# A change to a kernel

A Trainium2 kernel in raw Bass. Each change is traced through the code before it is run; then its result is given, and at the end why.

## The inputs

From the reference program:

~~~python
kernel_name = 'mk_gnn_preln_d2_gnn_r8_d6ea26'
~~~

The reference program's inputs, by name, type and shape:

~~~text
x: float32 [12500, 96]
src: int32 [400000]
dst: int32 [400000]
edge_attr_32: float32 [400000, 32]
edge_weight: float32 [400000]
L0_gnn_mW1: float32 [128, 96]
L0_gnn_mb1: float32 [96]
L0_gnn_mW2: float32 [96, 96]
L0_gnn_mb2: float32 [96]
L0_gnn_gW1: float32 [128, 96]
L0_gnn_gb1: float32 [96]
L0_gnn_gW2: float32 [96, 1]
L0_gnn_gb2: float32 [1]
L0_gnn_uW1: float32 [192, 96]
L0_gnn_ub1: float32 [96]
L0_gnn_uW2: float32 [96, 96]
L0_gnn_ub2: float32 [96]
L0_gnn_ln_g: float32 [96]
L0_gnn_ln_b: float32 [96]
L1_gnn_W0: float32 [96, 96]
L1_gnn_b0: float32 [96]
L1_gnn_W1: float32 [96, 96]
L1_gnn_b1: float32 [96]
L1_gnn_Wr0: float32 [96, 96]
L1_gnn_br0: float32 [96]
L1_gnn_Wr1: float32 [96, 96]
L1_gnn_br1: float32 [96]
~~~

## The kernel

This version passes the check below. Parts that the changes do not touch are left out, as marked.

~~~python
import contextlib
import concourse.bass as bass
import concourse.mybir as mybir
from concourse.alu_op_type import AluOpType as ALU
F32 = mybir.dt.float32
I32 = mybir.dt.int32
BF16 = mybir.dt.bfloat16
F16 = mybir.dt.float16
ACT = mybir.ActivationFunctionType
AX = mybir.AxisListType
N = 12500
E = 400000
D = 96
ED = 32
P = 128
EPS = 1e-5
TILES_PER_CHUNK = 7
CHUNK = P * TILES_PER_CHUNK
# ... lines 19 to 22 left out
GROUP = 8
# ... lines 24 to 37 left out
H2 = 2 * D
# ... lines 39 to 45 left out
PAD_GROUPS = -(-(EDGES - E) // (P * GROUP))
QUAD_SPARED = [min(QUAD - 1, max(0, PAD_TILES - QUAD * s)) for s in range(QUADS_PER_ITER)]
GROUP_SPARED = [min(GROUP - 1, max(0, PAD_TILES - GROUP * b)) for b in range(GROUPS_PER_ITER)]
HALF = CHUNK // 2
HALVES = 2 * CHUNKS
# ... lines 51 to 71 stand in the diff
HALF_BLOCKS = BLOCKS // 2
HALF_Z = HALF_BLOCKS * FAN
Z_PAD = HALF_Z + 1
SLOTS = 4
# ... lines 76 to 84 stand in the diff
PASSES = 2 * (N // WINDOW + 1)
NEVER = 1.0e6
# ... lines 87 to 94 stand in the diff
PREP_STEPS = (18, 6, 8)
ALL_PREP = sum(PREP_STEPS)
UPD_ROWS = D + 3
# ... lines 98 to 119 left out
def build(nc, io):
    ctx = contextlib.ExitStack()
    with ctx:
        def sb(name, shape, dt=F32):
            return ctx.enter_context(nc.sbuf_tensor(name, shape, dt))
        def ps(name, columns):
            return ctx.enter_context(nc.psum_tensor(name, [P, columns], F32))
        def sem(name):
            return ctx.enter_context(nc.semaphore(name))
        def dram(name, shape):
            return nc.dram_tensor(name, shape, F32).ap()
        def sb_in(phase, name, shape, dt=F32):
            return phase.enter_context(nc.sbuf_tensor(name, shape, dt))
        src_table = dram("src_table", [CHUNKS, P, TILES_PER_CHUNK * H2])
        conv_table = [dram(f"conv_table{l}", [CHUNKS, P, CF]) for l in range(2)]
        h_src = dram("h_src", [CHUNKS, P, CF])
        x1_keep = dram("x1_keep", [CHUNKS, P, CF])
        dinv_rows = dram("dinv_rows", [CHUNKS, P, TILES_PER_CHUNK])
# ... lines 138 to 144 stand in the diff
        src_rows = src_table.rearrange("c p (k f) -> (c p k) f", f=H2)
        conv_rows = [t.rearrange("c p (k f) -> (c p k) f", f=D) for t in conv_table]
        acc = sb("acc", [P, ACC])
        with contextlib.ExitStack() as edges_phase:
            rel = sb_in(edges_phase, "rel", [P, TILES])
            weight = sb_in(edges_phase, "weight", [P, TILES])
            attr = [sb_in(edges_phase, f"attr{b}", [P, 2 * P]) for b in range(GROUPS_PER_ITER)]
            w_attr = sb_in(edges_phase, "w_attr", [P, QUAD * H2])
            lim_g = sb_in(edges_phase, "lim_g", [GB, 8, 4])
            diag = sb_in(edges_phase, "diag", [GB, 5, GB])
            msg_w2_t = sb_in(edges_phase, "msg_w2_t", [D, D + 1])
            upd_bottom = sb_in(edges_phase, "upd_bottom", [D, D])
        table_sb = sb("table_sb", [P, BLOCKS * D])
        with contextlib.ExitStack() as source_phase:
            s_c0 = sb_in(source_phase, "s_c0", [P, TILES_PER_CHUNK * H2])
            w_src = sb_in(source_phase, "w_src", [D + 1, H2])
            centring = sb_in(source_phase, "centring", [D, D])
        with contextlib.ExitStack() as edges_phase:
            prod = sb_in(edges_phase, "prod", [P, QUAD, D])
            msg = [sb_in(edges_phase, f"msg{b}", [P, QUAD, ACC_ROWS]) for b in range(2)]
            hot = [sb_in(edges_phase, f"hot{b}", [P, QUAD, WINDOW]) for b in range(2)]
# ... lines 166 to 172 stand in the diff
            rows_more = sb_in(conv_phase, "rows_more", [P, GROUP * D])
        with contextlib.ExitStack() as edges_phase:
            side_res = sb_in(edges_phase, "side_res", [P, 5, SIDE_TILES])
            with contextlib.ExitStack() as prep_phase:
                never = sb_in(prep_phase, "never", [P, MASKED])
                prep_i = [sb_in(prep_phase, f"prep_i{i}", [P, SLICE], I32) for i in range(3)]
                prep_b = [sb_in(prep_phase, f"prep_b{i}", [P, SLICE], BF16) for i in range(2)]
                prep = [sb_in(prep_phase, f"prep{i}", [P, SLICE]) for i in range(12)]
                prep_rel = sb_in(prep_phase, "prep_rel", [P, SLICE])
            blocks = [sb_in(edges_phase, f"blocks{h}", [P, BLOCKS, QUAD_FANS]) for h in range(2)]
            y_s = [sb_in(edges_phase, f"one_hot_src{i}", [P, 4, P], BF16) for i in range(SLOTS)]
            z_s = [sb_in(edges_phase, f"one_hot_dst{i}", [P, 2 * Z_PAD], BF16) for i in range(SLOTS)]
        with contextlib.ExitStack() as node_phase:
            t_c = sb_in(node_phase, "t_c", [P, CHUNK])
            m_c = sb_in(node_phase, "m_c", [P, CF])
            buf_q = sb_in(node_phase, "buf_q", [P, CF])
# ... lines 189 to 195 stand in the diff
        base_f = sb("base_f", [P, GROUPS])
        base_i = sb("base_i", [1, GROUPS], I32)
        first_base = sb("first_base", [P, GROUPS])
# ... lines 199 to 205 left out
        side_ok = sb("side_ok", [P, SLICES])
# ... lines 207 to 225 left out
        conv_w = [sb(f"conv_w{l}", [D, H2]) for l in range(2)]
        conv_b = [sb(f"conv_b{l}", [D, 1]) for l in range(2)]
        mix_b = [sb(f"mix_b{l}", [D, 1]) for l in range(2)]
        mix_b_half = [sb(f"mix_b_half{l}", [D, 1]) for l in range(2)]
# ... lines 230 to 246 left out
        mix_s, dinv_c = buf_h[0][0:D, 0:HALF], buf_h[0][0:D, HALF:CHUNK]
        mix_a, mix_c = buf_b[0][0:D, 0:HALF], buf_b[0][0:D, HALF:CHUNK]
        tab_c = s_c0[:, 0:CF]
        src_ids = [sb(f"src_ids{b}", [P, GROUP], I32) for b in range(GROUPS_PER_ITER)]
        hid = [hid_all[:, QUAD * H2 * s:QUAD * H2 * (s + 1)].rearrange("p (t f) -> p t f", f=H2)
               for s in range(QUADS_PER_ITER)]
        logit = [sb(f"logit{b}", [P, QUAD]) for b in range(2)]
# ... lines 254 to 261 stand in the diff
        conv_s = [[t.rearrange("p (t w) -> p t w", w=WINDOW) for t in step] for step in hots_of]
        streams = hid_all[:, STEP_GROUPS * GROUP * D:]
        conv_ids = [streams[:, STEP_TILES * j:STEP_TILES * (j + 1)].bitcast(I32) for j in range(2)]
# ... lines 265 to 270 stand in the diff
        lim = setup_edges[:, TILES:TILES + 2 * GROUPS].rearrange("p (m g) -> p m g", m=2)
        span = sb("span", [GB, 2])
        top = sb("top", [P, 2])
        top_i = sb("top_i", [P, 2], I32)
        pa = ps("pa", 1024)
        pb = ps("pb", 1024)
        sg = [ps("sg0", 512), ps("sg1", 512)]
        bd = ps("bd", 1024)
        px, const = bd[:, 0:512], bd[:, 512:1024]
# ... lines 280 to 287 stand in the diff
        s_pool_const = sem("pool_const")
        s_setup = sem("setup_steps")
        s_setup_pe = sem("setup_pe")
# ... lines 291 to 360 left out
        cv = [{k: sem(f"conv{l}_{k}") for k in
               ("hot", "weighted", "seg", "acc", "shift",
                "base", "eaten", "out", "added")} for l in range(2)]
        s_conv_ids = [sem(f"conv_ids{j}_in") for j in range(2)]
        s_conv_edges = [sem(f"conv_edges{j}_in") for j in range(2)]
# ... lines 366 to 372 stand in the diff
        s_final = sem("out_steps")
        s_out = sem("out_stored")
        block = ctx.enter_context(nc.Block())
# ... lines 376 to 381 left out
        def chunk(t, c):
            return t[bass.ds(c, 1), :, :].rearrange("o p f -> (o p) f")
# ... lines 384 to 407 left out
        def over_chunks(eng, body, begin=0):
# ... lines 409 to 425 left out
        def wait_apart(eng, semaphore, value):
            eng.wait_ge(semaphore, value)
            if not isinstance(value, int):
                eng.sem_inc(s_passed, 1)
# ... lines 430 to 435 left out
        def edge_pass(eng, rounds, iteration, round_end=None, parts=None, round_start=None, alone=0):
            with eng.Fori(0, rounds) as r:
                n0 = eng.snap(r * ITERS)
                o0 = eng.snap(r * OCTETS)
                if round_start:
                    round_start(r)
                iteration(0, n0, True, False, None)
                with eng.Fori(0, SLICES) as c:
                    done = eng.snap(r * SLICES + c)
                    for i in range(SLICE_ITERS):
                        if parts and parts[i]:
# ... lines 447 to 452 stand in the diff
                    it = eng.snap(o + BUILD_FROM)
                    iteration(it, n0 + it, False, False, (o, eng.snap(o0 + o)))
                iteration(ITERS - 1, n0 + (ITERS - 1), False, True, (OCTETS - 1, o0 + (OCTETS - 1)))
                if round_end:
                    round_end(r)
        def load_passes(eng):
            eng.wait_ge(s_passes, 1)
            return eng.value_load(passes_i[0:1, 0:1], min_val=1, max_val=PASSES)
        def conv_pass(p, l, passes):
            return p if l == 0 else passes + p
        def group_of(k, slot):
            return k * STEP_GROUPS - LEAD_SKIP + slot
# ... lines 465 to 483 left out
        def _(sp):
# ... lines 485 to 496 left out
            for t in range(QUAD):
                sp.dma_start(w_attr[ED * t:ED * (t + 1), H2 * t:H2 * (t + 1)], io["w_attr"]).then_inc(s_weights, 16)
# ... lines 499 to 510 left out
                if not is_at(c, 0, 1):
                    table(c - 2, p)
            over_chunks(sp, source)
            table(CHUNKS - 2, CHUNKS % 2)
# ... lines 515 to 521 stand in the diff
            def edges(it, n, first, last, build):
                for b in range(GROUPS_PER_ITER):
                    if not first:
                        for s in (2 * b, 2 * b + 1):
                            wait_apart(sp, s_gath[s], gathered(it - 1, QUAD, QUAD_SPARED[s]))
                    sp.dma_start(src_ids[b][:, :], chunk(io["src"], it * 2 + b)).then_inc(s_ids[b], 16)
                    if not first:
                        sp.wait_ge(s_attr_mm, QUADS_PER_ITER * (n - 1) + 2 * b + 2)
                    sp.dma_start(attr[b][:, :], chunk(io["attr"], it * 2 + b)).then_inc(s_attr[b], 16)
# ... lines 531 to 535 left out
            def load_side_edges(c, done):
                cols = bass.ds(MAIN_TILES + c * SLICE, SLICE)
                sp.dma_start(prep_i[0][:, :], io["src_side"][:, bass.ds(c * SLICE, SLICE)]).then_inc(s_prep_in, 16)
                sp.dma_start(prep_i[1][:, :], io["dst"][:, cols]).then_inc(s_prep_in, 16)
                sp.dma_start(prep_i[2][:, :], io["dst"][0:1, cols].partition_broadcast(P)).then_inc(s_prep_in, 16)
            def keep_side_rel(c, done):
                wait_apart(sp, s_prep, done * ALL_PREP + ALL_PREP)
# ... lines 543 to 554 left out
            sp.sem_inc(s_built, BUILT_CREDIT)
            sp.sem_inc(s_evac, EVAC_CREDIT)
# ... lines 557 to 591 left out
            for l in range(2):
# ... lines 593 to 596 left out
                def load_edges(j, k, late, skip=0):
                    tile0, width = GROUP * group_of(k, skip), GROUP * (STEP_GROUPS - skip)
                    sp.dma_start(conv_rel[j][:, GROUP * skip:],
                                 rel_keep[:, bass.ds(late * MAIN_TILES + tile0, width)]).then_inc(s_conv_edges[j], 16)
                    sp.dma_start(conv_wt[j][:, GROUP * skip:],
                                 io["weight"][:, bass.ds(late * SIDE_TILES + tile0, width)]).then_inc(s_conv_edges[j], 16)
                def load_step_after(j, m, k, n0, late, s=cv[l]):
                    for slot in slots_of(k):
                        wait_apart(sp, s_rows[j][slot], rows_gathered(m, j, slot))
                    load_ids(j, k + 2, late)
                    wait_apart(sp, s["weighted"], n0 + group_of(k, STEP_GROUPS))
                    load_edges(j, k + 2, late)
                def load_base(u, s=cv[l]):
                    sp.dma_start(side_base, io["dst"][0:1, bass.ds(MAIN_TILES + u * SIDE, SIDE)]).then_inc(s["base"], 16)
                def load_mix_half(h, s=mx, l=l):
                    sp.dma_start(feat_half[:, :], half_chunk(feat_keep[l], h)).then_inc(s["in"], 16)
                    sp.dma_start(dinv_c, dinv_halves[bass.ds(h, 1), :].partition_broadcast(D)).then_inc(s["in"], 16)
                def store_mix_half(h, s=mx, l=l):
                    sp.dma_start(half_chunk(mix_scale[l], h), mix_s).then_inc(s["out"], 16)
                    sp.dma_start(half_chunk(mix_add[l], h), mix_a).then_inc(s["out"], 16)
# ... lines 617 to 632 stand in the diff
                sp.sem_inc(cv[l]["eaten"], EATEN_CREDIT)
                sp.sem_inc(cv[l]["out"], OUT_CREDIT)
                if l == 0:
                    sp.sem_inc(mx["done"], 1)
                    sp.sem_inc(mx["out"], 32)
# ... lines 638 to 640 left out
                with sp.Fori(0, passes) as p:
                    wait_apart(sp, s_round[l + 1], p + 1)
                    late = sp.value_load(late_i[0:1, bass.ds(p, 1)], min_val=0, max_val=1)
                    n0, u0 = sp.snap(p * MAIN_GROUPS), sp.snap(p * UNITS)
                    h0 = sp.snap(conv_pass(p, l, passes) * HALVES)
                    for k in range(2):
                        load_ids(k, k, late, LEAD_SKIP if k == 0 else 0)
# ... lines 648 to 656 stand in the diff
                wait_apart(sp, cv[l]["eaten"], passes * (UNITS * PIECES) + EATEN_CREDIT)
                wait_apart(sp, cv[l]["seg"], passes * MAIN_GROUPS + SEG_CREDIT)
                def load_mix(c, p, s=cb[l], l=l):
                    sp.dma_start(in_halves(scale_c[p]), whole_chunk(mix_scale[l], c)).then_inc(s[f"in{p}"], 16)
                    sp.dma_start(in_halves(add_c[p]), whole_chunk(mix_add[l], c)).then_inc(s[f"in{p}"], 16)
                def store_kept(c, p):
                    sp.wait_ge(cb[0]["kept"], c + 1)
# ... lines 664 to 667 left out
                def combine(c, p, pair, l=l):
                    sp.wait_ge(cb[l]["steps"], COMB_STEPS * c + COMB_STEPS)
# ... lines 670 to 692 left out
        def _(pool):
# ... lines 694 to 764 left out
            for l in range(2):
                pool.wait_ge(tb[l]["out"], 16 * CHUNKS)
                if l == 1:
                    pool.wait_ge(cb[0]["kept"], CHUNKS)
                def gather_group(n, j, slot, spared, s=cv[l], l=l):
                    wait_apart(pool, s["seg"], n + (SEG_CREDIT - 2 * STEP_GROUPS + 1))
                    for t in range(spared, GROUP):
                        col = GROUP * slot + t
                        pool.indirect_dma_start(
                            out=conv_g[j][slot][:, t, :], out_offset=None, in_=conv_rows[l],
                            in_offset=bass.IndirectOffsetOnAxis(ap=conv_ids[j][:, col:col + 1], axis=0),
                        ).then_inc(s_rows[j][slot], 16)
                def gather_step(k, j, m, n0, c0):
                    wait_apart(pool, s_conv_ids[j], c0 * (16 * STEPS_OF[j]) + m * 16 + 16)
                    for slot in slots_of(k):
# ... lines 780 to 787 stand in the diff
                    for k in range(LEAD_STEPS):
                        gather_step(k, k % 2, k // 2, n0, c0)
                    with pool.Fori(0, UNITS) as u:
                        conv_unit(u, n0, c0)
                    wait_apart(pool, cv[l]["acc"], n0 + (MAIN_GROUPS + ACC_CREDIT))
                    every = [(j, slot) for j in range(2) for slot in range(STEP_GROUPS)]
                    gathers_back(pool, [s_rows[j][slot] for j, slot in every],
                                 [rows_gathered(STEPS_OF[j] - 1, j, slot) for j, slot in every], s_round[l + 1])
                if l == 0:
                    with pool.Fori(0, CHUNKS) as c:
                        pool.wait_ge(cb[0]["steps"], COMB_STEPS * c + COMB_READ)
                        pool.tensor_copy(columns(acc, c, D), zero[0:D, :].to_broadcast([D, CHUNK])).then_inc(s_acc0[2], 1)
        @block.tensor
        def _(pe):
# ... lines 802 to 847 left out
            def build_block(t, nb):
                y, z = y_s[t % SLOTS], z_s[t % SLOTS]
                pe.wait_ge(s_yz, nb * OCTET + (t + 1))
                pe.wait_ge(s_evac, nb * OCTET + (t + EVAC_CREDIT))
# ... lines 852 to 877 left out
            def edges_end(r):
                pe.wait_ge(s_acc, r * GROUPS + GROUPS)
                pe.wait_ge(s_evac, r * SIDE_TILES + (SIDE_TILES + EVAC_CREDIT))
# ... lines 881 to 921 left out
            for l in range(2):
                pe.wait_ge(tb[l]["scaled"], 2 * CHUNKS)
                def segment(k, j, m, slot, n0, s=cv[l]):
                    if slot == 0 and not (isinstance(k, int) and k < 2):
                        pe.wait_ge(s["acc"], n0 + group_of(k - 1, ACC_CREDIT))
                    pe.wait_ge(s_rows[j][slot], rows_gathered(m, j, slot))
                    pe.wait_ge(s["weighted"], n0 + group_of(k, slot + 1))
                    for t in range(GROUP):
                        op = nc.tensor.matmul(sg[j][0:D, WINDOW * slot:WINDOW * (slot + 1)], conv_g[j][slot][:, t, :],
                                              conv_s[j][slot][:, t, :], start=(t == 0), stop=(t == GROUP - 1))
# ... lines 932 to 978 stand in the diff
                        table_rows(c, p, 1)
                    else:
                        pe.wait_ge(cb[1]["steps"], COMB_STEPS * c + COMB_STEPS)
# ... lines 982 to 987 left out
        def _(act):
# ... lines 989 to 991 left out
            nc.scalar.activation(gate_b2_half[:, :], gate_b2[:, :], ACT.Copy, scale=0.5).then_inc(s_bias, 1)
            act.wait_ge(s_setup_pe, 1)
            nc.scalar.activation(msg_upd[:, :], px[0:D + 1, 400:400 + D], ACT.Copy).then_inc(s_bias, 1)
            for l in range(2):
                nc.scalar.activation(mix_b_half[l][:, :], mix_b[l][:, :], ACT.Copy, scale=0.5).then_inc(s_bias, 1)
            act.wait_ge(s_bias, 5)
            def copy_transposed(c, p, pair, semaphore, kept):
                for k0, k1 in ((0, 4), (4, TILES_PER_CHUNK)):
                    nc.scalar.activation(h_t[p][0:D, P * k0:P * k1], pa[0:D, P * k0:P * k1], ACT.Copy).then_inc(semaphore, 1)
                after(act, kept[p], 16 * pair)
                for k0, k1 in ((0, 4), (4, TILES_PER_CHUNK)):
                    nc.scalar.activation(by_tile(feat_c[p][:, :])[:, k0:k1, :],
                                         pa[0:D, P * k0:P * k1].rearrange("r (k p) -> r k p", p=P),
                                         ACT.Copy).then_inc(semaphore, 1)
            def evacuate(c, p, pair):
# ... lines 1007 to 1010 left out
                for i, (out, bank) in enumerate(copies):
                    act.wait_ge(s_src_mm, SRC_COPIES * c + i + 1)
                    nc.scalar.activation(out, bank, ACT.Copy).then_inc(s_src_ev, 1)
# ... lines 1014 to 1028 left out
            def tanh(n, s, free):
# ... lines 1030 to 1032 left out
                nc.scalar.activation(gate_t[s % 2][:, :], logit[s % 2][:, :], ACT.Tanh,
                                     bias=gate_b2_half[:, 0:1], scale=0.5).then_inc(s_tanh, 1)
# ... lines 1035 to 1040 left out
            def keep_block(t, nb):
# ... lines 1042 to 1044 left out
                act.wait_ge(s_built, nb * OCTET + (t + 1 + BUILT_CREDIT))
                nc.scalar.activation(
                    blocks[h][:, :, FAN * t4:FAN * (t4 + 1)].rearrange("p (h b) d -> p h b d", h=2),
                    bd[:, :].rearrange("p (h z) -> p h z", h=2)[:, :, 0:HALF_Z].rearrange(
                        "p h (b d) -> p h b d", d=FAN), ACT.Copy).then_inc(s_evac, 1)
# ... lines 1050 to 1079 left out
            def prepared(c, done):
                act.wait_ge(s_prep, done * ALL_PREP + sum(PREP_STEPS))
                act.wait_ge(s_prep_out, done * 16 + 32)
# ... lines 1083 to 1085 left out
            def hidden(c):
                act.wait_ge(s_up_u, c + 1)
                after(act, s_up_mm, c)
                for i in range(2):
                    nc.scalar.activation(u_t[0:D, HALF * i:HALF * (i + 1)], pb[0:D, 512 * i:512 * i + HALF],
                                         ACT.Gelu, bias=upd_b1[:, 0:1]).then_inc(s_up_g, 1)
                nc.scalar.activation(u_t[GATE_ROW:ACC_ROWS, :], acc[GATE_ROW:ACC_ROWS, bass.ds(c * CHUNK, CHUNK)],
                                     ACT.Copy).then_inc(s_up_g, 1)
# ... lines 1094 to 1109 left out
            for l in range(2):
                act.wait_ge(tb[l]["scaled"], 2 * CHUNKS)
                if l == 0:
                    for h in range(2):
                        act.wait_ge(s_block_out[h], rounds * (32 * OCTETS) + 32)
                        act.wait_ge(s_feat_new[h], 16 * (CHUNKS // 2))
# ... lines 1116 to 1149 stand in the diff
                        after(act, tb[1]["mm"], c - 1)
                        after(act, s_kept_out[p], 16 * pair)
                        nc.scalar.activation(h_t[p][0:D, :], pre_c[p], ACT.Relu).then_inc(cb[0]["kept"], 1)
                    over_chunks(act, keep)
        @block.vector
        def _(dve):
# ... lines 1156 to 1270 left out
            def add(it, n, s):
                i = QUADS_PER_ITER * n + s
                dve.wait_ge(s_gath[s], gathered(it, QUAD, QUAD_SPARED[s]))
# ... lines 1274 to 1286 left out
            def gate(it, n, s, free):
# ... lines 1288 to 1296 left out
            def pick_sides(o, nb):
                v.tensor_copy(side_now[:, :, :], side_res[:, :, bass.ds(o * OCTET, OCTET)]).then_inc(s_pick, 1)
            def spread_sides(s, nb):
# ... lines 1300 to 1302 left out
                dve.wait_ge(s_built, nb * OCTET + (t0 + 2 + BUILT_CREDIT - SLOTS))
# ... lines 1304 to 1348 left out
            def side_sources(c, done):
# ... lines 1350 to 1352 left out
                dve.wait_ge(s_prep_in, done * 48 + 48)
                dve.wait_ge(s_prep_out, done * 16 + 16)
# ... lines 1355 to 1438 left out
            dve.wait_ge(s_prep_out, rounds * (16 * SLICES) + 16)
# ... lines 1440 to 1512 left out
            for l in range(2):
# ... lines 1514 to 1517 left out
                def spread_group(n, j, slot, s=cv[l]):
                    dve.wait_ge(s["seg"], n + (SEG_CREDIT - 2 * STEP_GROUPS + 1))
# ... lines 1520 to 1527 left out
                def spread_step(k, j, m, slot, n0, c0):
                    if slot == slots_of(k)[0]:
                        dve.wait_ge(s_conv_edges[j], c0 * (32 * STEPS_OF[j]) + m * 32 + 32)
                    spread_group(n0 + group_of(k, slot), j, slot)
                def add_group(k, j, slot, n0, late, chained, s=cv[l]):
                    g = group_of(k, slot)
                    start = dve.value_load(base_i[0:1, bass.ds(late * LATE_GROUPS + g, 1)], min_val=0, max_val=NODES)
                    window = acc[0:D, bass.ds(start, WINDOW)]
                    dve.wait_ge(s["acc"], n0 + g + ACC_CREDIT)
                    after(dve, s_chain, chained)
                    dve.wait_ge(s["seg"], n0 + group_of(k, STEP_GROUPS) + SEG_CREDIT)
                    v.tensor_tensor(window, window, sg[j][0:D, WINDOW * slot:WINDOW * (slot + 1)],
                                    ALU.add).then_inc(s["acc"], 1)
                def add_side(t0, t1, nu, groups, s=cv[l]):
                    if t0 == 0:
                        dve.sem_clear(s_chain)
                    wait_apart(dve, s["base"], nu * 16 + 16)
                    _, starts = nc.values_load_multi_w_load_instructions(
                        side_base[0:1, t0:t1], engines=[mybir.EngineType.DVE], min_val=0, max_val=N - 1,
                        skip_runtime_bounds_check_because="they are destinations of edges, and so nodes")
                    dve.wait_ge(s["out"], nu + (1 + OUT_CREDIT))
                    dve.wait_ge(s["acc"], groups + ACC_CREDIT)
                    for t, start in zip(range(t0, t1), starts):
                        window = acc[0:D, bass.ds(start, FAN)]
                        after(dve, s_chain, t)
                        v.tensor_tensor(window, window, side_out[:, FAN * t:FAN * (t + 1)], ALU.add).then_inc(s_chain, 1)
                    if t1 == SIDE:
                        dve.wait_ge(s_chain, SIDE)
                        dve.sem_inc(s["added"], 1)
                def mix(h, hn, s=mx, l=l):
                    do = Steps(dve, s["steps"], hn * MIX_STEPS)
# ... lines 1559 to 1565 stand in the diff
                    do.wait()
                    do.did(v.tensor_tensor(mix_a, mix_a, dinv_c, ALU.mult))
                    do.did(v.tensor_tensor(mix_s, mix_c, dinv_c, ALU.mult))
                    do.wait()
                    do.did(v.scalar_tensor_tensor(out=mix_a, in0=mix_a, scalar=conv_b[l][:, 0:1], in1=own,
                                                  op0=ALU.add, op1=ALU.subtract))
                    do.wait()
                    do.did(v.tensor_tensor(mix_a, mix_a, mix_c, ALU.mult))
                    do.wait()
                    assert do.n == MIX_STEPS
                    v.tensor_tensor(mix_a, mix_a, own, ALU.add).then_inc(s["done"], 1)
# ... lines 1577 to 1592 stand in the diff
                                  pass_f[:, bass.ds(p, 1)])
                    n0, u0 = dve.snap(p * MAIN_GROUPS), dve.snap(p * UNITS)
                    h0 = dve.snap(conv_pass(p, l, passes) * HALVES)
                    c0 = dve.snap(conv_pass(p, l, passes))
                    wait_apart(dve, s_round[l + 1], p + 1)
                    for k in range(-1, LEAD_STEPS):
                        for slot in slots_of(k + 1):
                            spread_step(k + 1, (k + 1) % 2, (k + 1) // 2, slot, n0, c0)
# ... lines 1601 to 1609 stand in the diff
                        add_group(STEPS - 1, (STEPS - 1) % 2, slot, n0, late, SIDE)
                    for t in range(0, SIDE, ADD_PART):
                        add_side(t, t + ADD_PART, u0 + (UNITS - 1), n0 + MAIN_GROUPS)
# ... lines 1613 to 1621 left out
                    do = Steps(dve, s["steps"], COMB_STEPS * c)
# ... lines 1623 to 1642 left out
                if l == 0:
                    scale_table(CHUNKS - 1, 1)
                    dve.wait_ge(cb[0]["kept"], CHUNKS)
# ... lines 1646 to 1698 left out
~~~

## The check

Each version is built for the chip and then run in the instruction-level simulator with its race detector on. The run must end, and the outputs must be finite and agree with the reference within bounds. A version can fail by a data race, a semaphore race, a deadlock, NaN or inf, wrong values, a read of memory that it has not written, or a refusal by the build. The simulator fills memory that was never written with NaN and refuses most reads of bytes that still belong to an earlier tile.

## Change 1, to the kernel above

~~~diff
--- before.py
+++ after.py
@@ -51,21 +51,22 @@
 BLOCKS = CHUNKS * TILES_PER_CHUNK
 FAN = 7
 OCTET = 8
-UNIT_QUADS = 10
+UNIT_QUADS = 18
 SIDE = QUAD * UNIT_QUADS
-UNITS = 35
+UNITS = 18
 SIDE_TILES = SIDE * UNITS
 SIDE_QUADS = SIDE_TILES // QUAD
 OCTETS = SIDE_TILES // OCTET
 MAIN_TILES = TILES - SIDE_TILES
 STEP_GROUPS = 3
 STEP_TILES = STEP_GROUPS * GROUP
-UNIT_GROUPS = 2 * STEP_GROUPS
+UNIT_STEPS = 4
+UNIT_GROUPS = UNIT_STEPS * STEP_GROUPS
 MAIN_GROUPS = MAIN_TILES // GROUP
 LEAD_GROUPS = MAIN_GROUPS - UNITS * UNIT_GROUPS
 LEAD_STEPS = -(-LEAD_GROUPS // STEP_GROUPS)
 LEAD_SKIP = LEAD_STEPS * STEP_GROUPS - LEAD_GROUPS
-STEPS = LEAD_STEPS + 2 * UNITS
+STEPS = LEAD_STEPS + UNIT_STEPS * UNITS
 STEPS_OF = [(STEPS + 1) // 2, STEPS // 2]
 FANS = SIDE * FAN
 QUAD_FANS = QUAD * FAN
@@ -76,9 +77,15 @@
 PIECES = 14
 PIECE_BLOCKS = BLOCKS // PIECES
 PIECE_Z = PIECE_BLOCKS * QUAD_FANS
-RING = 7
-SEGMENT_AFTER = (1, 3, 6, 8, 10, 13)
-ADD_PARTS = 4
+HALF_PIECES = PIECES // 2
+RING = 4
+RING_TURNS = 2 * PIECES // RING
+MIX_UNITS = HALVES // 2
+MIX_AFTER = (2, 8)
+MIX_STEPS_AT = (1, 3)
+TANH_AFTER = (6, 12)
+SEGMENT_AFTER = tuple(-(-(m + 1) * PIECES // UNIT_GROUPS) - 1 for m in range(UNIT_GROUPS))
+ADD_PARTS = 6
 ADD_PART = SIDE // ADD_PARTS
 LATE_GROUPS = SIDE_TILES // GROUP
 MASKED = MAIN_TILES - SIDE_TILES
@@ -87,8 +94,8 @@
 ROUNDER = 12582912.0
 CONV_SPARED = [min(GROUP - 1, max(0, PAD_TILES - GROUP * b)) for b in range(LEAD_GROUPS)]
 SEG_CREDIT, ACC_CREDIT, SIDE_CREDIT = 2 * STEP_GROUPS, STEP_GROUPS, 1
-BUILT_CREDIT, EVAC_CREDIT, EATEN_CREDIT, OUT_CREDIT = SLOTS, 1, RING, 1
-SLICES = 5
+BUILT_CREDIT, EVAC_CREDIT, EATEN_CREDIT, OUT_CREDIT = SLOTS, 1, RING, 2
+SLICES = 6
 SLICE = SIDE_TILES // SLICES
 SLICE_ITERS = 4
 BUILD_FROM = ITERS - OCTETS
@@ -138,7 +145,7 @@
         mix_scale = [dram(f"mix_scale{l}", [HALVES, D, HALF]) for l in range(2)]
         mix_add = [dram(f"mix_add{l}", [HALVES, D, HALF]) for l in range(2)]
         feat_src = dram("feat_src", [HALVES, D, HALF])
-        adjacency = [dram(f"adjacency{i}", [RING, P, SIDE_QUADS, PIECE_Z]) for i in range(2)]
+        adjacency = [dram(f"adjacency{i}", [HALF_PIECES, P, SIDE_QUADS, PIECE_Z]) for i in range(2)]
         feat_keep = [dram(f"feat_keep{l}", [HALVES, D, HALF]) for l in range(2)]
         rel_keep = dram("rel_keep", [P, 2 * MAIN_TILES])
         dinv_halves = dinv_rows.rearrange("c (h p) k -> (c h) (p k)", h=2)
@@ -166,7 +173,6 @@
         with contextlib.ExitStack() as conv_phase:
             hot_own = [sb_in(conv_phase, f"conv_hot{b}", [P, GROUP * WINDOW]) for b in range(2)]
             feat_half = sb_in(conv_phase, "feat_half", [D, HALF])
-            side_out = sb_in(conv_phase, "side_out", [D, FANS])
         work_end = sb("work_end", [P, 1752])
         with contextlib.ExitStack() as conv_phase:
             ring = [sb_in(conv_phase, f"ring{i}", [P, UNIT_QUADS, PIECE_Z]) for i in range(RING)]
@@ -189,7 +195,8 @@
             h_t = [sb_in(node_phase, f"h_t{p}", [D + 1, CHUNK]) for p in range(2)]
             feat_c = [sb_in(node_phase, f"feat_c{p}", [D, CHUNK]) for p in range(2)]
             setup_edges = sb_in(node_phase, "setup_edges", [P, TILES + 2 * GROUPS])
-        node_end = sb("node_end", [P, 5 * SIDE_TILES + 2 * BLOCKS * QUAD_FANS + SLOTS * (2 * P + Z_PAD)])
+        node_end = sb("node_end", [P, max(5 * SIDE_TILES + 2 * BLOCKS * QUAD_FANS + SLOTS * (2 * P + Z_PAD),
+                                          RING * UNIT_QUADS * PIECE_Z + GROUP * D)])
         feat_space = [sb(f"feat_in{p}", [P, CHUNK]) for p in range(2)]
         feat_in = [t[0:D, :] for t in feat_space]
         side_now = sb("side_now", [P, 5, OCTET])
@@ -254,8 +261,8 @@
         gate_t = [sb(f"gate_t{b}", [P, QUAD]) for b in range(2)]
         count_i = hid_all[:, QUAD * H2 * 3:QUAD * H2 * 3 + 2 * Z_PAD].bitcast(I32)
         rows_own = [hid_all[:, GROUP * D * b:GROUP * D * (b + 1)] for b in range(STEP_GROUPS)]
-        rows_of = [[feat_space[0][:, 0:GROUP * D], feat_space[1][:, 0:GROUP * D], rows_own[0]],
-                   [rows_own[1], rows_own[2], rows_more[:, :]]]
+        rows_of = [[feat_space[0][:, 0:GROUP * D], rows_own[0], rows_own[1]],
+                   [feat_space[1][:, 0:GROUP * D], rows_own[2], rows_more[:, :]]]
         hots_of = [[hot_own[0][:, :], x_c[0][:, 0:GROUP * WINDOW], x_c[1][:, 0:GROUP * WINDOW]],
                    [hot_own[1][:, :], buf_h[1][:, 0:GROUP * WINDOW], buf_b[1][:, 0:GROUP * WINDOW]]]
         conv_g = [[t.rearrange("p (t f) -> p t f", f=D) for t in step] for step in rows_of]
@@ -265,6 +272,7 @@
         conv_rel = [streams[:, STEP_TILES * j:STEP_TILES * (j + 1)] for j in range(2, 4)]
         conv_wt = [streams[:, STEP_TILES * j:STEP_TILES * (j + 1)] for j in range(4, 6)]
         side_base = streams[0:1, 6 * STEP_TILES:6 * STEP_TILES + SIDE].bitcast(I32)
+        side_out = streams[0:D, 6 * STEP_TILES + SIDE:6 * STEP_TILES + SIDE + FANS]
         side_diag = prod[:, :, :].rearrange("p t f -> p (t f)")[:, 0:P]
         dst_f = setup_edges[:, 0:TILES]
         dst_i = dst_f.bitcast(I32)
@@ -280,8 +288,8 @@
         iota, gate_w2_now = iota_now[:, :], gate_w2[:, :]
         attr_ps = [pa, pb]
         table_ps = [px[:, 0:4 * D], const[:, WINDOW + D:WINDOW + 4 * D]]
-        gate_ps = own_ps = px[0:D, 0:HALF]
-        side_ps = const[0:D, 0:FANS].rearrange("r (q z) -> r q z", q=UNIT_QUADS)
+        gate_ps, own_ps = pa[0:D, 0:HALF], pa[0:D, 512:512 + HALF]
+        side_ps = [px[0:D, 0:FANS], const[0:D, 0:FANS]]
         side_all_ps = px[:, 4 * D:4 * D + P]
         s_weights = sem("weights_in")
         s_edges = sem("edges_in")
@@ -366,7 +374,7 @@
         s_rows = [[sem(f"conv_rows{j}{slot}") for slot in range(STEP_GROUPS)] for j in range(2)]
         s_chain = sem("side_chain")
         s_ring = [sem(f"ring{i}_in") for i in range(RING)]
-        mx = {k: sem(f"mix_{k}") for k in ("in", "gate", "own", "tanh", "steps", "done", "out")}
+        mx = {k: sem(f"mix_{k}") for k in ("in", "gate", "tanh", "steps", "done", "out")}
         cb = [{k: sem(f"comb{l}_{k}") for k in ("in0", "in1", "steps", "kept")} for l in range(2)]
         s_x1_in = [sem(f"x1_in{p}") for p in range(2)]
         s_out_t = sem("out_transposed")
@@ -447,6 +455,8 @@
                             parts[i](c, done)
                         it = eng.snap(c * SLICE_ITERS + (1 + i))
                         iteration(it, n0 + it, False, False, None)
+                with eng.Fori(1 + SLICES * SLICE_ITERS, BUILD_FROM) as it:
+                    iteration(it, n0 + it, False, False, None)
                 for o in range(alone):
                     iteration(BUILD_FROM + o, n0 + (BUILD_FROM + o), False, False, (o, o0 + o))
                 with eng.Fori(alone, OCTETS - 1) as o:
@@ -515,7 +525,7 @@
             table(CHUNKS - 1, (CHUNKS - 1) % 2)
             def store_blocks(o, nb, h):
                 wait_apart(sp, s_evac, nb * OCTET + (QUAD * (h + 1) + EVAC_CREDIT))
-                kept = blocks[h][:, :, :].rearrange("p (i c b) z -> p i c (b z)", i=2, c=RING)
+                kept = blocks[h][:, :, :].rearrange("p (i c b) z -> p i c (b z)", i=2, c=HALF_PIECES)
                 for i in range(2):
                     sp.dma_start(adjacency[i][:, :, bass.ds(o * 2 + h, 1), :].rearrange("c p q z -> p c (q z)"),
                                  kept[:, i, :, :]).then_inc(s_block_out[h], 16)
@@ -617,16 +627,21 @@
                 def conv_unit(u, n0, u0, h0, late, mix, more, s=cv[l], m=mx):
                     nu = u0 + u
                     if mix:
-                        wait_apart(sp, m["done"], h0 + u + 1)
-                        load_mix_half(u)
-                    if more:
-                        for k in (LEAD_STEPS, LEAD_STEPS + 1):
-                            load_step_after(k % 2, u + k // 2, u * 2 + k, n0, late)
+                        wait_apart(sp, m["done"], h0 + u * 2 + 1)
+                        load_mix_half(u * 2)
+                    for k in range(UNIT_STEPS):
+                        if more or k < UNIT_STEPS - 2:
+                            step = k + LEAD_STEPS
+                            load_step_after(step % 2, u * 2 + step // 2, u * UNIT_STEPS + step, n0, late)
+                        if mix and k == 1:
+                            wait_apart(sp, m["done"], h0 + u * 2 + 2)
+                            store_mix_half(u * 2)
+                            load_mix_half(u * 2 + 1)
                     wait_apart(sp, s["added"], nu + SIDE_CREDIT)
                     load_base(u)
                     if mix:
-                        wait_apart(sp, m["done"], h0 + u + 2)
-                        store_mix_half(u)
+                        wait_apart(sp, m["done"], h0 + u * 2 + 3)
+                        store_mix_half(u * 2 + 1)
                 sp.sem_inc(cv[l]["seg"], SEG_CREDIT)
                 sp.sem_inc(cv[l]["acc"], ACC_CREDIT)
                 sp.sem_inc(cv[l]["added"], SIDE_CREDIT)
@@ -648,9 +663,9 @@
                         load_edges(k, k, late, LEAD_SKIP if k == 0 else 0)
                     for k in range(LEAD_STEPS):
                         load_step_after(k % 2, k // 2, k, n0, late)
-                    with sp.Fori(0, HALVES) as u:
+                    with sp.Fori(0, MIX_UNITS) as u:
                         conv_unit(u, n0, u0, h0, late, True, True)
-                    with sp.Fori(HALVES, UNITS - 1) as u:
+                    with sp.Fori(MIX_UNITS, UNITS - 1) as u:
                         conv_unit(u, n0, u0, h0, late, False, True)
                     conv_unit(UNITS - 1, n0, u0, h0, late, False, False)
                     wait_apart(sp, mx["out"], h0 * 32 + (32 * HALVES + 32))
@@ -780,8 +795,8 @@
                         g = group_of(k, slot)
                         gather_group(n0 + g, j, slot, CONV_SPARED[g] if isinstance(g, int) else 0)
                 def conv_unit(u, n0, c0):
-                    for k in (LEAD_STEPS, LEAD_STEPS + 1):
-                        gather_step(u * 2 + k, k % 2, u + k // 2, n0, c0)
+                    for k in range(LEAD_STEPS, LEAD_STEPS + UNIT_STEPS):
+                        gather_step(u * UNIT_STEPS + k, k % 2, u * 2 + k // 2, n0, c0)
                 pool.sem_inc(s_round[l + 1], 1)
                 with pool.Fori(0, passes) as p:
                     n0, c0 = pool.snap(p * MAIN_GROUPS), pool.snap(conv_pass(p, l, passes))
@@ -932,47 +947,46 @@
                     op.then_inc(s["seg"], 1)
                 def unit_segment(i, u, n0):
                     k, slot = LEAD_STEPS + i // STEP_GROUPS, i % STEP_GROUPS
-                    segment(u * 2 + k, k % 2, u + k // 2, slot, n0)
-                def piece(i, loaded, s=cv[l]):
-                    slot = i % RING
-                    pe.wait_ge(s_ring[slot], loaded * 32 + (16 * (i // RING) + 16))
+                    segment(u * UNIT_STEPS + k, k % 2, u * 2 + k // 2, slot, n0)
+                def piece(w, i, loaded, s=cv[l]):
+                    turn, slot = divmod(PIECES * w + i, RING)
+                    pe.wait_ge(s_ring[slot], loaded * (16 * RING_TURNS) + (16 * turn + 16))
                     for b in range(PIECE_BLOCKS):
                         k = PIECE_BLOCKS * i + b
-                        op = nc.tensor.matmul(side_ps, table_sb[:, D * k:D * (k + 1)],
+                        op = nc.tensor.matmul(side_ps[w].rearrange("r (q z) -> r q z", q=UNIT_QUADS), table_sb[:, D * k:D * (k + 1)],
                                               ring[slot][:, :, QUAD_FANS * b:QUAD_FANS * (b + 1)],
                                               start=(k == 0), stop=(k == BLOCKS - 1))
                     op.then_inc(s["eaten"], 1)
-                def mix_gate(h, m=mx, l=l):
+                def mix_products(h, m=mx, l=l):
                     pe.wait_ge(m["in"], h * 32 + 32)
                     pe.wait_ge(m["done"], h + 1)
-                    nc.tensor.matmul(gate_ps, conv_w[l][:, D:H2], feat_half[:, :], start=True, stop=True).then_inc(m["gate"], 1)
-                def mix_own(h, m=mx, l=l):
-                    pe.wait_ge(m["tanh"], h + 1)
-                    nc.tensor.matmul(own_ps, conv_w[l][:, 0:D], feat_half[:, :], start=True, stop=True).then_inc(m["own"], 1)
-                def conv_unit(u, n0, u0, h0, r0, mix, s=cv[l]):
-                    loaded = pe.snap(r0 + u)
-                    pe.wait_ge(s["out"], u0 + u + OUT_CREDIT)
+                    nc.tensor.matmul(gate_ps, conv_w[l][:, D:H2], feat_half[:, :], start=True, stop=True)
+                    nc.tensor.matmul(own_ps, conv_w[l][:, 0:D], feat_half[:, :], start=True, stop=True).then_inc(m["gate"], 1)
+                def conv_unit(u, w, n0, u0, h0, loaded, mix, s=cv[l]):
+                    pe.wait_ge(s["out"], u0 + u + (OUT_CREDIT - 1))
                     for i in range(PIECES):
-                        piece(i, loaded)
+                        piece(w, i, loaded)
                         if i in SEGMENT_AFTER:
                             m = SEGMENT_AFTER.index(i)
                             unit_segment(m, u, n0)
-                            if mix and m == 0:
-                                mix_gate(h0 + u)
-                            if mix and m == 2:
-                                mix_own(h0 + u)
+                            if mix and m in MIX_AFTER:
+                                mix_products(h0 + (u * 2 + MIX_AFTER.index(m)))
+                def conv_pair(v, n0, u0, h0, r0, mix):
+                    loaded = pe.snap(r0 + v)
+                    for w in range(2):
+                        conv_unit(pe.snap(v * 2 + w), w, n0, u0, h0, loaded, mix)
                 with pe.Fori(0, passes) as p:
                     n0, u0 = pe.snap(p * MAIN_GROUPS), pe.snap(p * UNITS)
                     c0 = conv_pass(p, l, passes)
-                    h0, r0 = pe.snap(c0 * HALVES), pe.snap(c0 * UNITS)
+                    h0, r0 = pe.snap(c0 * HALVES), pe.snap(c0 * (UNITS // 2))
                     wait_apart(pe, s_round[l + 1], p + 1)
                     for k in range(LEAD_STEPS):
                         for slot in slots_of(k):
                             segment(k, k % 2, k // 2, slot, n0)
-                    with pe.Fori(0, HALVES) as u:
-                        conv_unit(u, n0, u0, h0, r0, True)
-                    with pe.Fori(HALVES, UNITS) as u:
-                        conv_unit(u, n0, u0, h0, r0, False)
+                    with pe.Fori(0, MIX_UNITS // 2) as v:
+                        conv_pair(v, n0, u0, h0, r0, True)
+                    with pe.Fori(MIX_UNITS // 2, UNITS // 2) as v:
+                        conv_pair(v, n0, u0, h0, r0, False)
                 def combine(c, p, pair, l=l):
                     if l == 0:
                         pe.wait_ge(cb[0]["kept"], c + 1)
@@ -1116,34 +1130,42 @@
                 else:
                     for p in range(2):
                         act.wait_ge(s_kept_out[p], 16 * (CHUNKS // 2))
-                def load_piece(i, u, nu, s=cv[l]):
+                def load_piece(w, i, u, nu, s=cv[l]):
+                    slot = (PIECES * w + i) % RING
                     act.wait_ge(s["eaten"], nu * PIECES + (i - RING + 1 + EATEN_CREDIT))
-                    act.dma_start(ring[i % RING][:, :, :], adjacency[i // RING][i % RING, :, bass.ds(u * UNIT_QUADS, UNIT_QUADS), :]
-                                  ).then_inc(s_ring[i % RING], 16)
-                def conv_unit(u, u0, h0, mix, more, s=cv[l], m=mx, l=l):
+                    act.dma_start(ring[slot][:, :, :],
+                                  adjacency[i // HALF_PIECES][i % HALF_PIECES, :, bass.ds(u * UNIT_QUADS, UNIT_QUADS), :]
+                                  ).then_inc(s_ring[slot], 16)
+                def mix_tanh(h, m=mx, l=l):
+                    act.wait_ge(m["gate"], h + 1)
+                    nc.scalar.activation(mix_c, gate_ps, ACT.Tanh, bias=mix_b_half[l][:, 0:1],
+                                         scale=0.5).then_inc(m["tanh"], 1)
+                def conv_unit(u, w, u0, h0, mix, more, s=cv[l]):
                     nu = act.snap(u0 + u)
                     for i in range(RING, PIECES):
-                        load_piece(i, u, nu)
-                        if mix and i == RING + 2:
-                            act.wait_ge(m["gate"], h0 + u + 1)
-                            nc.scalar.activation(mix_c, gate_ps, ACT.Tanh, bias=mix_b_half[l][:, 0:1],
-                                                 scale=0.5).then_inc(m["tanh"], 1)
+                        load_piece(w, i, u, nu)
+                        if mix and i in TANH_AFTER:
+                            mix_tanh(h0 + (u * 2 + TANH_AFTER.index(i)))
                     if more:
                         for i in range(RING):
-                            load_piece(i, u + 1, nu + 1)
+                            load_piece(w + 1, i, u + 1, nu + 1)
                     act.wait_ge(s["eaten"], nu * PIECES + (PIECES + EATEN_CREDIT))
                     act.wait_ge(s["added"], nu + SIDE_CREDIT)
-                    nc.scalar.activation(side_out[:, :], const[0:D, 0:FANS], ACT.Copy,
+                    nc.scalar.activation(side_out, side_ps[w], ACT.Copy,
                                          scale=side_flag[0:D, 0:1]).then_inc(s["out"], 1)
+                def conv_pair(v, u0, h0, mix, more=True):
+                    for w in range(2):
+                        conv_unit(act.snap(v * 2 + w), w, u0, h0, mix, more or w == 0)
                 with act.Fori(0, passes) as p:
                     u0, h0 = act.snap(p * UNITS), act.snap(conv_pass(p, l, passes) * HALVES)
                     for i in range(RING):
-                        load_piece(i, 0, u0)
-                    with act.Fori(0, HALVES) as u:
-                        conv_unit(u, u0, h0, True, True)
-                    with act.Fori(HALVES, UNITS - 1) as u:
-                        conv_unit(u, u0, h0, False, True)
-                    conv_unit(UNITS - 1, u0, h0, False, False)
+                        load_piece(0, i, 0, u0)
+                    with act.Fori(0, MIX_UNITS // 2) as v:
+                        conv_pair(v, u0, h0, True)
+                    with act.Fori(MIX_UNITS // 2, UNITS // 2 - 1) as v:
+                        conv_pair(v, u0, h0, False)
+                    with act.Fori(UNITS // 2 - 1, UNITS // 2) as v:
+                        conv_pair(v, u0, h0, False, False)
                 if l == 0:
                     def keep(c, p, pair):
                         act.wait_ge(cb[0]["steps"], COMB_STEPS * c + COMB_STEPS)
@@ -1559,7 +1581,6 @@
                     own = feat_half[:, :]
                     dve.wait_ge(s["tanh"], hn + 1)
                     do.did(v.tensor_scalar(mix_c, mix_c, 0.5, 0.5, ALU.mult, ALU.add))
-                    dve.wait_ge(s["own"], hn + 1)
                     dve.wait_ge(s["in"], hn * 32 + 32)
                     dve.wait_ge(s["out"], hn * 32 + 32)
                     do.did(v.tensor_tensor(mix_a, own_ps, dinv_c, ALU.mult))
@@ -1577,16 +1598,19 @@
                 def conv_unit(u, n0, u0, h0, c0, late, with_sides, with_mix, more):
                     nu = dve.snap(u0 + u)
                     done = 0
-                    for k in (LEAD_STEPS, LEAD_STEPS + 1):
+                    for at in range(UNIT_STEPS):
+                        k = LEAD_STEPS + at
                         for slot in range(STEP_GROUPS):
-                            if more or k == LEAD_STEPS:
-                                spread_step(u * 2 + (k + 1), (k + 1) % 2, u + (k + 1) // 2, slot, n0, c0)
-                            add_group(u * 2 + (k - 1), (k - 1) % 2, slot, n0, late, done)
-                            if with_sides and slot > 0:
-                                add_side(done, done + ADD_PART, nu - 1, n0 + group_of(u * 2 + (k - 1), slot + 1))
+                            if more or at < UNIT_STEPS - 1:
+                                spread_step(u * UNIT_STEPS + (k + 1), (k + 1) % 2, u * 2 + (k + 1) // 2, slot, n0, c0)
+                            add_group(u * UNIT_STEPS + (k - 1), (k - 1) % 2, slot, n0, late, done)
+                            if with_sides and slot > 0 and done < SIDE:
+                                add_side(done, done + ADD_PART, nu - 1,
+                                         n0 + group_of(u * UNIT_STEPS + (k - 1), slot + 1))
                                 done += ADD_PART
-                    if with_mix:
-                        mix(u, h0 + u)
+                        if with_mix and at in MIX_STEPS_AT:
+                            h = u * 2 + MIX_STEPS_AT.index(at)
+                            mix(h, h0 + h)
                 with dve.Fori(0, passes) as p:
                     late = dve.value_load(late_i[0:1, bass.ds(p, 1)], min_val=0, max_val=1)
                     place_windows(Steps(dve, cv[l]["shift"], p * 4), iota_now[:, :], pass_shift[:, bass.ds(p, 1)],
@@ -1601,9 +1625,9 @@
                         for slot in slots_of(k - 1) if k > 0 else ():
                             add_group(k - 1, (k - 1) % 2, slot, n0, late, 0)
                     conv_unit(0, n0, u0, h0, c0, late, False, True, True)
-                    with dve.Fori(1, HALVES) as u:
+                    with dve.Fori(1, MIX_UNITS) as u:
                         conv_unit(u, n0, u0, h0, c0, late, True, True, True)
-                    with dve.Fori(HALVES, UNITS - 1) as u:
+                    with dve.Fori(MIX_UNITS, UNITS - 1) as u:
                         conv_unit(u, n0, u0, h0, c0, late, True, False, True)
                     conv_unit(UNITS - 1, n0, u0, h0, c0, late, True, False, False)
                     for slot in range(STEP_GROUPS):
~~~

### Trace

1. The hunks in order.
 - Constants: units of 18 quads (`SIDE` 72), 18 units, four steps per unit, `RING` 4, two mixes per unit, `ADD_PARTS` 6, `OUT_CREDIT` 2, `SLICES` 6.
 - `adjacency` is indexed by `HALF_PIECES`. `side_out` moves into `streams`, `node_end` becomes a max, and `rows_of` is permuted.
 - PSUM: `gate_ps` and `own_ps` go to the two banks of `pa`; `side_ps` alternates `px` and `const`. Semaphore `own` goes.
 - `edge_pass` gains a plain loop, and `store_blocks` uses `c=HALF_PIECES`.
 - SP, Pool, PE, ACT and DVE unit bodies are rewritten for four steps, PE and ACT in pairs of units.

2. Sizes. The old `BUILD_FROM` was 1+5*4=21 with `OCTETS` 175, so `ITERS`=196 and `TILES`=3136. Now `SIDE_TILES`=1296, `OCTETS`=162, `MAIN_TILES`=1840, `MAIN_GROUPS`=230, `LEAD_GROUPS`=230-216=14, `LEAD_STEPS`=5, `LEAD_SKIP`=1, `STEPS`=77. `SLICE`=216 divides exactly. `BUILD_FROM`=34; the slices cover iterations 1..24, and the new Fori covers 25..33. Each iteration is issued once.

3. Space. Does the ring fit its overlay? One ring slot is 18*196=3528 floats; four make 14112, and `rows_more` brings 14880. `node_end` is max(6480+5488+2400=14368, 14880), so the fit is exact. The node phase needs 896+672+672+1792+1792+3920=9744. The total is 8 floats below the old 14888. The prep overlay falls from 5096 to 4216 floats above a smaller `side_res`. In `streams`, width 3072-2304=768, the ids, rel and weights take 144, `side_base` 72 and `side_out` 504: 720 in all.

4. Is the overlay free when the ring is filled? ACT waits for `tb[l]["scaled"]`, `s_block_out` and `s_feat_new` before any ring load. The blocks, one-hots, `h_t` and `feat_c` beneath are finished by then. `rows_more` now lies over the end of `z_s`; Pool waits `tb[l]["out"]`, after the edge phase.

5. Spared gathers. `PAD_TILES` is 11, so group 0 spares 7 tiles and group 1 spares 3. PE still multiplies all eight, so could unwritten rows give NaN? Group 0 is step 0 slot 1 and group 1 is slot 2: `rows_own[0]` and `rows_own[1]`, the same buffers as before for those groups, in `hid_all`, which the edge phase filled. That is what the permutation preserves. In a late pass the first 544 tiles are masked, beyond the 11. `rows_gathered` is left out; its name takes m, j, slot, and its handling of skip 1 is not visible.

6. PSUM shapes. `FANS`=504 floats fits a 512-column bank, and the matmul streams 18*28=504. Each accumulation group has its bank alone: w=0 in `px`, w=1 in `const`. The Trainium skill's PSUM page says a starting matmul clears the whole bank's bits in its quadrants, so sole use matters, and it holds. `gate_ps` is `pa` bank 0, `own_ps` bank 1.

7. Reuse of a side bank. PE at unit nu waits `out` >= nu+1. With credit 2 that is nu-1 evacuations, so unit nu-2 of the same bank has left. DVE's `nu + (1 + OUT_CREDIT)` with nu-1 requires nu evacuations, so unit nu-1's sums are in `side_out`. ACT waits `added` >= nu+1, credit 1, before overwriting it: all earlier additions are done. ACT reads one bank while PE writes the other.

8. Ring counts. A pair loads 28 pieces, 7 per slot. Piece w=1,i=0 is 14: turn 3, slot 2; ACT computes slot (14+0)%4=2. The wait is `loaded*112+64`, which is slot 2's fourth load. Piece 27 is turn 6, slot 3: +112. `r0`=c0*9 advances correctly per pass. A load of piece i waits eaten >= 14nu+i+1; minus credit 4 this is 14nu+i-3, which means the piece four back is eaten. So no two loads of one slot are in flight on its semaphore.

9. Removed `own` wait. Both products are issued back to back, and the second increments `gate`. The TensorE page states that matmuls complete in program order, so `gate` covers both. ACT waits `gate`, DVE waits `tanh`, then reads `own_ps`. The next pair waits `done` >= h+1, after DVE's last op of mix h-1. The old code needed a tanh wait because both shared `px`; separate banks remove it.
   Is `pa` free at first? `mix_products` also waits `in`, from a load SP issues after its earlier feature stores; the exact earlier `pa` waits are partly left out, but those stores depend on ACT's copies out of `pa`.

10. Mix by hand, unit u. SP waits `done` h0+2u+1, loads half 2u, and at k=1 waits h0+2u+2, stores 2u, loads 2u+1. At the end it waits +3 and stores 2u+1. DVE mixes after at=1 and at=3. `out` >= hn*32+32 with credit 32 requires every earlier store. `in` >= h*32+32 is met only by the loads up to h, because the next pair waits for `done`. For u=13 the halves are 26 and 27: 28 in all.

11. Could the tighter loop deadlock? `SEGMENT_AFTER` is (1,2,3,4,5,6,8,9,10,11,12,13). PE's first products follow piece 3; ACT's first tanh follows load 6, which needs only pieces 0..2 eaten. The second products follow piece 10; the tanh follows load 12, needing pieces 0..8. Neither waits on a load behind the tanh.
    The second products need half 2u+1 loaded, hence mix 2u, hence DVE through at=1. That needs segments m=0..2 and edges for step `LEAD_STEPS+2`, which SP loads at k=0. Segments 6..8 need the spread in at=1 and the adds of step `LEAD_STEPS`, also at=1. No cycle closes.
    SP at k=3 needs `weighted` for step +3, spread at at=2. `added` for unit nu-1 is complete at at=2 (six parts of 12). ACT's evacuation therefore proceeds before DVE's next at=0 side add.

12. Parity and ends. Step 4u+s has index 2u+s//2 and parity s%2, as all engines use. The last unit loads only k=0,1, steps 75 and 76, and spreads at=0..2. In the lead, DVE spreads up to step 5 and adds up to step 3; unit 0 adds step 4 first. Final steps add step 76 and six side parts.

13. Chain. `done` reaches 72 after at=2 and the `done < SIDE` test stops more; at=3 adds wait `s_chain` >= 72. The last part waits `SIDE` before `added`, so the next `sem_clear` has no increment pending. Side adds wait `acc`, and group adds wait both.

14. Late layout. `late * LATE_GROUPS + g` reaches 162+229=391 of 392 groups, and weights end at 1296+1840=3136. `blocks` splits 98=2*7*7, matching `adjacency`'s seven pieces of 196; quads reach 2*161+1=323 of 324.

15. Builder. Twelve start registers per part instead of ten is a small growth; the limit is not printed. Operands stay legal: one PSUM input per DVE op, and all start at partition 0.

16. Forecast. No printed line yields a fault. The riskiest new access is PE refilling a side bank ahead of evacuation, closed by `s["out"], u0 + u + (OUT_CREDIT - 1)` with alternating banks. The remaining doubt is in left-out helpers such as `rows_gathered` and the prep code. A pass is expected.

Verdict before the run: it passes the check (chance of passing: 84 in 100).

### Result

The version passed the check. It also gave the right result on a Trainium2 chip.

## Why change 1 passed

A near version read memory that it had not written, or went out of bounds:

~~~text
RuntimeError: Attempt to read data for sbuf tensor feat_in1 (id: 74) accessed memory that's partially uninitialized
~~~

From that version to this one:

~~~diff
--- before.py
+++ after.py
@@ -262,6 +262,6 @@
         count_i = hid_all[:, QUAD * H2 * 3:QUAD * H2 * 3 + 2 * Z_PAD].bitcast(I32)
         rows_own = [hid_all[:, GROUP * D * b:GROUP * D * (b + 1)] for b in range(STEP_GROUPS)]
-        rows_of = [[feat_space[0][:, 0:GROUP * D], feat_space[1][:, 0:GROUP * D], rows_own[0]],
-                   [rows_own[1], rows_own[2], rows_more[:, :]]]
+        rows_of = [[feat_space[0][:, 0:GROUP * D], rows_own[0], rows_own[1]],
+                   [feat_space[1][:, 0:GROUP * D], rows_own[2], rows_more[:, :]]]
         hots_of = [[hot_own[0][:, :], x_c[0][:, 0:GROUP * WINDOW], x_c[1][:, 0:GROUP * WINDOW]],
                    [hot_own[1][:, :], buf_h[1][:, 0:GROUP * WINDOW], buf_b[1][:, 0:GROUP * WINDOW]]]
~~~

`PAD_TILES` is 11, so `CONV_SPARED` lets group 0 skip 7 of its 8 gathers and group 1 skip 3, while `segment` still multiplies all 8 tiles over 128 partitions. The skipped tiles must therefore land in buffers already written.

The change moves those groups. `LEAD_GROUPS` goes from 7 to 14 and `LEAD_SKIP` from 2 to 1. Group 0 moves from step 0, slot 2 to step 0, slot 1. Group 1 moves from step 1, slot 0 to step 0, slot 2.

The old list would put group 0 in `feat_space[1]`. Its printed alias is `feat_in = [t[0:D, :] for t in feat_space]`, so partitions 96 to 127 are the likely unwritten part. The near version failed with "sbuf tensor feat_in1 ... partially uninitialized"; the message does not name the reader, likely group 0's matmul.

The line `rows_of = [[feat_space[0][:, 0:GROUP * D], rows_own[0], rows_own[1]],` puts groups 0 and 1 back in the parts of `hid_all` they had before. `feat_space[1]` first serves group 2 and `feat_space[0]` group 5. Neither spares a tile, so all their rows are gathered before the read.

The deciding rule comes from the check and the message: every byte a matmul reads must have been written.

The trace in hindsight. The forecast was right. Step 5 decided it: it placed group 0 and group 1 in `rows_own[0]` and `rows_own[1]`, "the same buffers as before for those groups", and said the permutation preserves this. The near run confirms that reason. 

Step 5 rested on left-out lines for the writes to `hid_all` and for `rows_gathered`, step 9 for earlier waits on `pa`, and step 15 for an unprinted register limit. The pass in the simulator settles these for the check, and the right result on the chip agrees.

To carry over. When a change alters the lead length or skip of a pipeline whose first groups omit some gathers, recompute which slot buffer each such group uses, and check that all partitions the matmul reads there were written earlier.
